# A change to a kernel

A Trainium2 kernel in raw Bass. Each change is traced through the code before it is run; then its result is given, and at the end why.

## The inputs

From the reference program:

~~~python
kernel_name = 'mk_gps_d2_gnn_r16_a26f34'
~~~

The reference program's inputs, by name, type and shape:

~~~text
x: float32 [3125, 256]
src: int32 [100000]
dst: int32 [100000]
edge_weight: float32 [100000]
L0_gnn_W_self: float32 [256, 256]
L0_gnn_W_neighbor: float32 [256, 256]
L0_gnn_bias: float32 [256]
L0_mix_W_qkv: float32 [256, 768]
L0_mix_b_qkv: float32 [768]
L0_mix_W_out: float32 [256, 256]
L0_mix_b_out: float32 [256]
L0_ffn_W1: float32 [256, 1024]
L0_ffn_b1: float32 [1024]
L0_ffn_Wg: float32 [1024, 8]
L0_ffn_bg: float32 [8]
L0_ffn_Wd: float32 [8, 1024, 256]
L0_ffn_bd: float32 [8, 256]
L1_gnn_weight: float32 [256, 256]
L1_gnn_bias: float32 [256]
L1_mix_Wq: float32 [256, 256]
L1_mix_bq: float32 [256]
L1_mix_Wk: float32 [256, 256]
L1_mix_bk: float32 [256]
L1_mix_Wv: float32 [256, 256]
L1_mix_bv: float32 [256]
L1_mix_Wo: float32 [256, 256]
L1_mix_bo: float32 [256]
L1_mix_W1: float32 [256, 1024]
L1_mix_b1: float32 [1024]
L1_mix_W2: float32 [1024, 256]
L1_mix_b2: float32 [256]
L1_mix_ln1_g: float32 [256]
L1_mix_ln1_b: float32 [256]
L1_mix_ln2_g: float32 [256]
L1_mix_ln2_b: float32 [256]
L1_ffn_Wg: float32 [256, 8]
L1_ffn_bg: float32 [8]
L1_ffn_W1: float32 [8, 256, 512]
L1_ffn_b1: float32 [8, 512]
L1_ffn_W2: float32 [8, 512, 256]
L1_ffn_b2: float32 [8, 256]
~~~

## The kernel

This version passes the check below. Parts that the changes do not touch are left out, as marked.

~~~python
import math
from contextlib import ExitStack
import concourse.bass as bass
from concourse import mybir
F32 = mybir.dt.float32
BF16 = mybir.dt.bfloat16
I32 = mybir.dt.int32
ALU = mybir.AluOpType
ACT = mybir.ActivationFunctionType
AX = mybir.AxisListType
N, E, D = 3125, 100000, 256
B = 125
NB = N // B
# ... lines 14 to 20 stand in the diff
H0, E0 = 1024, 8
# ... lines 22 to 28 left out
NS = NB // G
HALVES = ((0, 3 * B), (3 * B, G * B))
PT = 2 * B
MAXP = -(-N // PT)
CAP = N + PT
TAIL = G * B + PT
AB, P0 = 4, 9
AP = 4
ALL = tuple(range(GR))
LO, HI = ALL[:GR // 2], ALL[GR // 2:]
MID = {"rows": ((0, LO),), "heads": ((0, HI),), "norm": ((1, LO),), "hidden": ((1, HI),),
       "aggs": ((2, ALL),), "elu": ((3, LO),), "ranks": ((3, HI),)}
LAST = {"heads": ((0, ALL),), "norm": ((1, ALL),), "sums": ((2, ALL),)}
CSR = {3: (0,), 4: (1, 2), 5: (3, 4)}
NQ, NL = NS + 1, 3
ds = bass.ds
def take(eng, sem, n=1):
    eng.wait_ge(sem, n)
    eng.sem_clear(sem)
class Chain:
    def __init__(self, eng, sem):
        self.eng, self.sem, self.n = eng, sem, 0
# ... lines 51 to 54 left out
    def restart(self):
        if self.n:
            self.eng.sem_clear(self.sem)
        self.n = 0
def program(nc, a, out):
    ctx = ExitStack()
    with ctx:
        def sb(name, shape, dt=F32):
            return ctx.enter_context(nc.sbuf_tensor(name, shape, dt))
        def sem(name):
            return ctx.enter_context(nc.semaphore(name))
        def pair(name):
            return [sem(name + "0"), sem(name + "1")]
# ... lines 68 to 73 stand in the diff
        rows_a = nc.dram_tensor("rows_a", (N, 2 * D), F32).ap()
        rows_b = nc.dram_tensor("rows_b", (N, 3 * D), F32).ap()
        agg_rows0 = nc.dram_tensor("agg_rows0", (N, D), F32).ap()
        agg_rows1 = nc.dram_tensor("agg_rows1", (N, D + 1), F32).ap()
        rows_x = nc.dram_tensor("rows_x", (N, D), F32).ap()
        sorted_in = nc.dram_tensor("sorted_in", (E0 * CAP, D + 1), F32).ap()
        marks = nc.dram_tensor("marks", (4, D), F32).ap()
        expert_rows = nc.dram_tensor("expert_rows", (N, D), F32).ap()
        tile_min = nc.dram_tensor("tile_min", (TR, TC), F32).ap()
# ... lines 83 to 89 stand in the diff
        base = sb("base", [B, NB])
# ... lines 91 to 108 left out
        dst_tail = sb("dst_tail", [B, 1])
# ... lines 110 to 123 stand in the diff
        p_tab = sb("p_tab", [B, NB])
        ids_next, ids_held = sb("ids_next", [B, 2]), sb("ids_held", [B, 2])
        ids_cur = sb("ids_cur", [B, 2], I32)
# ... lines 127 to 139 left out
        adj = [w_adj[0:B, NB * 128 * i:NB * 128 * (i + 1)].rearrange("p (c d) -> p c d", c=NB) for i in range(2)]
# ... lines 141 to 143 left out
        w_h = sb("w_h", [128, KC, H0])
# ... lines 145 to 156 stand in the diff
        kvd = sb("kvd", [128, KC, 132])
# ... lines 158 to 168 left out
        def cut(at, n, parts=B):
            return arena[0:parts, at:at + n]
        row_a = cut(0, 2560).rearrange("p (i n) -> p i n", i=G)
        row_b = cut(2560, 3840).rearrange("p (i n) -> p i n", i=G)
        x1, f_out = (cut(n, 1280).rearrange("p (i n) -> p i n", i=G) for n in (6400, 8965))
# ... lines 174 to 185 left out
        n_big = cut(6400, 6400).rearrange("p (b d) -> p b d", b=NB)
        y_big = xg[0:B, 0:NB, 0:D]
# ... lines 188 to 196 stand in the diff
        b_tmp = agg_t[:, 0:D]
        agg_s = cut(10245, G * (D + 1)).rearrange("p (i n) -> p i n", i=G)
        kvf = cut(17800, 512, 128)
# ... lines 200 to 228 left out
        seen_in = [sem(f"edge_windows_loaded{g}") for g in range(NS)]
# ... lines 230 to 239 stand in the diff
        tail_full, tail_free, tail_oh_full = sem("tail_rows_full"), sem("tail_free"), sem("tail_onehot_full")
        pool_s = sem("pool_steps")
        agg_full, agg_free = sem("agg_ps_full"), sem("agg_ps_free")
        t_act, t_free = pair("turned_ps_full"), pair("turned_ps_free")
        h_act, h_dve, h_free = pair("hidden_ps_full"), pair("proj_ps_full"), pair("hidden_ps_free")
        y_dve, y_free = pair("y_ps_full"), pair("y_ps_free")
# ... lines 246 to 268 left out
        yout_full, ids_full, ids_free = pair("results_full"), sem("next_ids_full"), sem("next_ids_free")
# ... lines 270 to 292 left out
        def flat(ap):
            return ap.rearrange("p a d -> p (a d)")
# ... lines 295 to 421 left out
        def _(pool):
# ... lines 423 to 458 left out
            pool.sem_inc(xf_full, 1)
            tiles = a["dst"].rearrange("(t e) -> t e", e=B)
            for b in range(NB):
                pool.indirect_dma_start(near_i[:, b, :], None, tiles,
                                        bass.IndirectOffsetOnAxis(ap=first_i[:, b:b + 1], axis=0)).then_inc(near_in, 16)
            take(pool, first_rows)
            for g in range(NS):
                for i in range(G):
                    b = G * g + i
                    pool.indirect_dma_start(
                        seen[g][:, i, :, :].rearrange("p a k -> p (a k)").bitcast(I32), None, a["windows"],
                        bass.IndirectOffsetOnAxis(ap=first_i[:, b:b + 1], axis=0)).then_inc(seen_in[g], 16)
            for j in range(2):
# ... lines 472 to 486 stand in the diff
                with pool.Fori(0, n) as c:
                    at = nc.s_assert_within(pool.snap(lo + c), 0, NT - 1,
                                            skip_runtime_bounds_check_because="a block's last tile lies inside the list")
                    take(pool, tail_free)
                    pool.dma_start(edge_tail[:, :], a["edges"][ds(at * B, B), :]).then_inc(tail_in, 16)
                    pool.wait_ge(tail_in, pool.snap((before + begin + c + 1) * 16))
# ... lines 493 to 527 left out
            def scatter(n, src):
                take(pool, pos_full)
                for k in range(n):
                    for i in range(G):
                        pool.indirect_dma_start(
                            sorted_in, bass.IndirectOffsetOnAxis(ap=pos_cur[:, k, i:i + 1], axis=0),
                            src[:, i, :], None).then_inc(scattered, 16)
            def zero_tails(layer):
                take(pool, tails_known)
                for e in range(E0):
                    tail = pool.value_load(tail_tab[0:1, e:e + 1], min_val=CAP * e, max_val=CAP * e + N - G * B)
                    pool.dma_start(sorted_in[ds(tail, TAIL), :].rearrange("(i p) d -> p i d", p=B),
                                   pad_rows[:, :].unsqueeze(1).to_broadcast([B, TAIL // B, D + 1])).then_inc(tails_stored, 16)
# ... lines 541 to 547 stand in the diff
                gather(0, b, feat0, 0)
            pool.wait_ge(graph_done, 1)
# ... lines 550 to 554 left out
            pool.wait_ge(rowx_free, 16)
# ... lines 556 to 565 stand in the diff
                gather(1, b, feat1, total)
            pool.wait_ge(graph_done, 2)
# ... lines 568 to 573 left out
        def _(pe):
            def mm(o, w, r, first, last, check=True):
                return pe.matmul(o, w, r, start=first, stop=last, skip_group_check=not check)
            def zero(ps, cols, start, stop):
                return mm(ps[:, 0:cols], zero_w[:, :], zero_r[:, 0:cols], start, stop, False)
# ... lines 579 to 590 left out
                    pe.sem_clear(t_full)
# ... lines 592 to 598 stand in the diff
            for r in range(KC):
                for c in range(KC):
                    last = turn(ps_y[0], 128 * (KC * r + c), wqkvs[:, r, 2 * D + 128 * c:2 * D + 128 * c + 128], 128)
            last.then_inc(w_prep_ps, 1)
            take(pe, w_prep)
            for r in range(KC):
                for c in range(KC):
                    mm(ps_y[1][:, D * r:D * r + D], t4f[:, 128 * (KC * r + c):128 * (KC * r + c) + 128],
                       wo[:, c, :], c == 0, c == KC - 1)
            for c in range(KC):
# ... lines 609 to 651 stand in the diff
                    with pe.Fori(0, n) as c:
                        take(pe, tail_oh_full)
                        pe.wait_ge(tail_full, pe.snap((before + begin + c + 1) * 16))
                        if layer == 0:
                            mm(ps_agg[0:B, 260:260 + NB], row_tail[:, :], col_tail[:, :], False, False, False)
# ... lines 657 to 672 stand in the diff
                    for half, (lo, hi) in enumerate(HALVES):
                        take(pe, h_free[half])
# ... lines 675 to 677 left out
                        last.then_inc(h_act[half], 1)
# ... lines 679 to 684 left out
            def ranks():
# ... lines 686 to 690 left out
                mm(ps_t[0][0:B, E0 * G:E0 * G + E0], ones[0:B, 0:B], cum[:, G - 1, :], True, True).then_inc(ps_full, 1)
# ... lines 692 to 728 left out
            for s in range(NS):
                take(pe, v_full)
                turn_rows(y)
                for i in range(G):
# ... lines 733 to 740 left out
                    last.then_inc(y_dve[i % 2], 1)
# ... lines 742 to 755 left out
            zero(ps_kv, 512, False, True).then_inc(sums_full, 1)
# ... lines 757 to 759 left out
            mm(ps_t[0][:, 0:1], ones[0:B, :], covered[:, NB:NB + 1], True, True).then_inc(seen_ps, 1)
# ... lines 761 to 765 left out
            last.then_inc(y_dve[0], 1)
# ... lines 767 to 772 left out
            last.then_inc(y_dve[1], 1)
            pe.wait_ge(l_wh, 64)
# ... lines 775 to 781 stand in the diff
                    aggregate(q * 2 + j, j % 2, 0, 0)
            def layer0(s, more, final=False):
# ... lines 784 to 787 left out
                take(pe, v_full)
# ... lines 789 to 798 stand in the diff
                for i in range(G):
# ... lines 800 to 806 left out
            def project1(s):
                pe.wait_ge(nodes_full, s + 1)
                turn_rows(n_big[:, G * s:G * s + G, :])
                for i in range(G):
# ... lines 811 to 818 left out
                    last.then_inc(y_dve[i % 2], 1)
# ... lines 820 to 832 left out
            total = pe.value_load(cum_tab[0:1, NB:NB + 1], min_val=NB, max_val=MAXT * NB)
            for s in range(NS):
                project1(s)
# ... lines 836 to 843 stand in the diff
            aggregate(NQ - 1, (NQ - 1) % 2, 1, total)
# ... lines 845 to 847 left out
            def mixer(b, plan):
# ... lines 849 to 860 left out
                for i in range(G):
# ... lines 862 to 865 left out
                    last.then_inc(y_dve[i % 2], 1)
# ... lines 867 to 874 left out
                for i in range(G):
# ... lines 876 to 878 left out
                    last.then_inc(y_dve[i % 2], 1)
# ... lines 880 to 905 left out
        def _(act):
            chain = Chain(act, act_s)
            def copy_turned(n):
                for i in range(G):
# ... lines 910 to 912 left out
                    act.sem_inc(t_free[i % 2], 1)
# ... lines 914 to 921 left out
            def units(slot, n, b, func):
                for j in range(n):
                    for half, (lo, hi) in enumerate(HALVES):
                        take(act, h_act[half])
                        last = act.activation(ht[:, slot + j, lo:hi], ps_h[half][:, 0:hi - lo], func, bias=b(j))
                        if j < n - 1 or half == 0:
                            last.then_inc(h_free[half], 1)
                chain(last)
# ... lines 930 to 949 stand in the diff
                chain.restart()
            def keep_slots(groups):
                for g in groups:
                    for i in range(G):
                        n = G * g + i
# ... lines 955 to 961 stand in the diff
                    act.sem_inc(slot_used, 1)
# ... lines 963 to 966 left out
            def experts(layer, n, b):
                def copy_pair():
# ... lines 969 to 971 left out
                    act.sem_inc(t_free[0], 1)
# ... lines 973 to 1013 left out
                keep_slots(CSR.get(s, ()))
# ... lines 1015 to 1035 stand in the diff
                copy_turned(4)
                agg(1, LO)
# ... lines 1038 to 1061 left out
            with act.Fori(0, NS - 2) as s:
# ... lines 1063 to 1068 stand in the diff
                root(sd[:, :])
                messages(s)
            with act.Fori(0, NS) as s:
# ... lines 1072 to 1086 stand in the diff
                beside("rows", b, plan)
# ... lines 1088 to 1121 left out
        def _(dve):
# ... lines 1123 to 1127 left out
            def each(op, full, free):
                for i in range(G):
                    take(dve, full[i % 2])
                    last = op(i)
                    if i < G - 1:
                        last.then_inc(free[i % 2], 1)
                chain(last)
                dve.sem_inc(free[(G - 1) % 2], 1)
# ... lines 1136 to 1231 left out
            chain(dve.memset(st2[:, :], 0.0))
# ... lines 1233 to 1264 stand in the diff
                with dve.Fori(0, n):
# ... lines 1266 to 1271 left out
                    if layer == 0:
# ... lines 1273 to 1281 left out
                        ts(oh_tail[:, :], iota, dst_tail[:, 0:1], w_tail,
                           ALU.is_equal, ALU.mult).then_inc(tail_oh_full, 1)
                    else:
                        ts(oh_tail[:, :], iota, dst_tail[:, 0:1], None, ALU.is_equal).then_inc(tail_oh_full, 1)
# ... lines 1286 to 1304 left out
            def make_slots(groups):
                chain.restart()
                for g in groups:
# ... lines 1308 to 1324 left out
                    chain(tt(f3, f1, part(3), ALU.subtract))
# ... lines 1326 to 1335 stand in the diff
                take(dve, seen_ps)
                chain(ts(flag[:, 0:1], ps_t[0][:, 0:1], float(E), None, ALU.is_equal))
                dve.sem_inc(t_free[0], 1)
# ... lines 1339 to 1343 left out
                chain(dve.tensor_copy(tail_n[:, :], n_f[:, :]))
# ... lines 1345 to 1351 stand in the diff
            def running(masks):
# ... lines 1353 to 1362 left out
            def attend0(s, more):
                take(dve, xa_in, 32)
                dve.sem_inc(v_full, 1)
                for i in range(G):
                    take(dve, h_dve[i % 2])
                    tt(row_b[:, i, 0:512], ps_h[i % 2][0:B, :], bias0[:, 0:512], ALU.add).then_inc(h_free[i % 2], 1)
# ... lines 1369 to 1373 left out
                    if i < G - 1:
                        last.then_inc(y_free[i % 2], 1)
                chain(last)
                dve.sem_inc(y_free[0], 1)
# ... lines 1378 to 1403 left out
                dve.sem_inc(t_free[0], 1)
# ... lines 1405 to 1415 left out
            for c in range(KC):
                last = ts(kvf[:, D * c:D * c + D], ps_kv[:, D * c:D * c + D], st2[:, c:c + 1], 1.0 / math.sqrt(N),
# ... lines 1418 to 1424 stand in the diff
            dve.sem_inc(y_free[0], 1)
# ... lines 1426 to 1428 left out
            dve.sem_inc(y_free[1], 1)
            take(dve, rowa_free, 16)
# ... lines 1431 to 1444 stand in the diff
                chain(tt(lg[:, :, :], pr, cnt[:, :].unsqueeze(1).to_broadcast([B, G, E0]), ALU.add))
                chain(tt(cnt[:, :], cnt[:, :], ps_t[0][0:B, E0 * G:E0 * G + E0], ALU.add))
                dve.sem_inc(t_free[0], 1)
# ... lines 1448 to 1470 left out
            def experts(layer):
                for e in range(E0):
                    trips = dve.value_load(pair_tab[0:1, e:e + 1], min_val=1, max_val=MAXP)
                    first = dve.value_load(before_tab[0:1, e:e + 1], min_val=e, max_val=2 * N // PT + e)
                    dve.wait_ge(w_full[e % 2], loads(layer, e))
                    chain.restart()
                    with dve.Fori(0, trips) as t:
# ... lines 1478 to 1480 left out
                        for i in range(2):
                            dve.wait_ge(y_landed[layer][i], dve.snap((first + t + 1) * 16))
# ... lines 1483 to 1485 left out
                            dve.sem_inc(y_free[i], 1)
# ... lines 1487 to 1489 left out
                    if layer == 1 or e == E0 - 1:
                        for i in range(2):
                            dve.wait_ge(y_landed[layer][i], dve.snap((first + trips + 1) * 16))
# ... lines 1493 to 1495 left out
                dve.sem_inc(ids_free, 1)
# ... lines 1497 to 1516 stand in the diff
                landed = s * (16 * G) + 16
                dve.wait_ge(scattered, landed if isinstance(s, int) else dve.snap(landed))
# ... lines 1519 to 1527 stand in the diff
                chain(tt(lg[:, :, :], pg, bg_bc[:, :].unsqueeze(1).to_broadcast([B, G, 8]), ALU.add))
                dve.sem_inc(t_free[0], 1)
# ... lines 1530 to 1535 left out
                chain(tt(lt[:, :, :], lt[:, :, :], wide(st[:, 3, :]), ALU.mult))
# ... lines 1537 to 1550 stand in the diff
                h, n = h_big[:, at, :], n_big[:, at, :]
# ... lines 1552 to 1560 left out
            def project1(s):
                take(dve, k4_used)
                dve.memset(v1[:, :, :, 128:129], 1.0)
                for i in range(G):
                    take(dve, h_dve[i % 2])
                    tt(row_a[:, i, :], ps_h[i % 2][0:B, :], bias1[:, 0:512], ALU.add).then_inc(h_free[i % 2], 1)
# ... lines 1567 to 1569 left out
                    if i < G - 1:
                        last.then_inc(y_free[i % 2], 1)
                chain(last)
                dve.sem_inc(y_free[0], 1)
# ... lines 1574 to 1585 left out
                chain.restart()
# ... lines 1587 to 1592 stand in the diff
            root()
# ... lines 1594 to 1610 left out
            for h in range(4):
                p = slice(DH * h, DH * h + DH)
                kv = ps_kv[p, 0:258].rearrange("p (c n) -> p c n", c=KC)
# ... lines 1614 to 1635 stand in the diff
                beside("rows", s, plan)
                for i in range(G):
# ... lines 1638 to 1645 left out
                    if i < G - 1:
                        last.then_inc(h_free[i % 2], 1)
                chain(last)
                dve.sem_inc(h_free[0], 1)
# ... lines 1650 to 1664 left out
            def graph(s, plan):
# ... lines 1666 to 1673 left out
                chain(last)
# ... lines 1675 to 1681 stand in the diff
                dve.sem_inc(act_in, 1)
# ... lines 1683 to 1688 left out
                landed = s * (32 * G) + 16 * (NB + 1)
                dve.wait_ge(scattered, landed if isinstance(s, int) else dve.snap(landed))
# ... lines 1691 to 1697 left out
                dve.sem_inc(t_free[0], 1)
# ... lines 1699 to 1720 left out
def edge_rows(dst, src, weight):
    import numpy as np
    edges = np.stack([np.ascontiguousarray(v).view(np.int32) for v in (dst, src, weight)], axis=1)
    after = np.tile(np.array([[-1, 0, 0]], np.int32), (SL, 1))
    at = np.arange(0, E + 1, WS)[:, None] + np.arange(SL)[None, :]
# ... lines 1726 to 1744 left out
~~~

## The check

Each version is built for the chip and then run in the instruction-level simulator with its race detector on. The run must end, and the outputs must be finite and agree with the reference within bounds. A version can fail by a data race, a semaphore race, a deadlock, NaN or inf, wrong values, a read of memory that it has not written, or a refusal by the build. The simulator fills memory that was never written with NaN and refuses most reads of bytes that still belong to an earlier tile. The race detector takes semaphore waits and drains, with what follows from them, as order. Queue order serves between TensorE's matmuls and transposes, except in the row-tile case below; on another engine it does not order a compute instruction's write after an earlier compute instruction's read, whatever the distance. It also counts as data races, when nothing orders them, two engines on one PSUM bank and 32-partition quadrant, reads included; two matmuls from different row tiles of one tiling mode into one bank and quadrant; and two Pool instructions in which different Q7 cores both read or both write the same 16 partitions, the cores being counted from each operand's start partition. A wait on an engine's compute instruction covers its earlier compute instructions. Most reads of SBUF or PSUM bytes last written under another tensor's name are refused, padding included.

## Change 1, to the kernel above

~~~diff
--- before.py
+++ after.py
@@ -14,7 +14,8 @@
 KC = D // 128
 NT = E // B
 TR, TC = 100, NT // 100
-GR, GJ = 4, 8
+GR, GJ = 4, 16
+QJ = 4
 SL, WS = 64, 4
 HW = 2 * NB
 MAXT = NT
@@ -68,6 +69,7 @@
         banks = [ctx.enter_context(nc.psum_tensor(f"bank{i}", [128, 512], F32)) for i in range(8)]
         ps_agg, ps_kv = banks[0], banks[7]
         ps_t, ps_h, ps_y = banks[1:3], banks[3:5], banks[5:7]
+        ps_adj = (banks[7], banks[6])
         ps_u = (banks[3], banks[4], banks[2], banks[7])
         feat0 = nc.dram_tensor("feat0", (N, D), F32).ap()
         feat1 = nc.dram_tensor("feat1", (N, D), F32).ap()
@@ -83,7 +85,8 @@
         tile_max = nc.dram_tensor("tile_max", (TR, TC), F32).ap()
         block_lo = nc.dram_tensor("block_lo", (NB, 1), I32).ap()
         block_n = nc.dram_tensor("block_n", (NB, 1), I32).ap()
-        slots = nc.dram_tensor("slots", (NB * 128, 5 * SL), BF16).ap()
+        slots = nc.dram_tensor("slots", (NB * 128, 3 * SL), F32).ap()
+        counts = nc.dram_tensor("counts", (N, NB * 128), BF16).ap()
         ident = sb("ident", [128, 128])
         iota_all = sb("iota_all", [128, B])
         iota = iota_all[0:B, :]
@@ -110,14 +113,12 @@
         src_tail = sb("src_tail", [B, 4])
         xg = sb("xg", [B, NB + 1, D + 1])
         oh_tail, row_tail, col_tail = sb("oh_tail", [B, B]), sb("row_tail", [B, B]), sb("col_tail", [B, NB])
-        row_hot = sb("row_hot", [128, GR, B * 2 * GJ], BF16)
-        col_hot = sb("col_hot", [128, GR, HW * 2 * GJ], BF16)
-        row_hots = [row_hot[:, k, :].rearrange("p (r j) -> p r j", j=2 * GJ) for k in range(GR)]
-        col_hots = [col_hot[:, k, :].rearrange("p (c j) -> p c j", j=2 * GJ) for k in range(GR)]
+        row_hot = sb("row_hot", [128, 2, GJ, B])
+        count_a = sb("count_a", [128, NB * 64])
         ident_b = sb("ident_b", [128, 128], BF16)
         col_no = sb("col_no", [128, HW])
         covered, flag, first_f, first_i = (
-            sb("covered", [B, NB + 1]), sb("flag", [128, 3]), sb("first_f", [B, 3, NB]), sb("first_i", [B, NB], I32))
+            sb("covered", [B, NB + 1]), sb("flag", [128, 2]), sb("first_f", [B, 3, NB]), sb("first_i", [B, NB], I32))
         id_half = sb("id_half", [B, NB])
         inv_out = sb("inv_out", [B, NB])
         pos_cur = sb("pos_cur", [B, 2, G], I32)
@@ -145,12 +146,9 @@
         w_x = sb("w_x", [128, 8 * D])
         wqkvs = w_x[:, :].rearrange("p (c n) -> p c n", c=KC)
         w2m = w_x[:, :].rearrange("p (j n) -> p j n", j=JF)
-        wqkv1 = sb("wqkv1", [128, KC, 3 * D])
-        hot_tab = wqkv1[:, :, :].rearrange("p c n -> p (c n)")
-        row_no = hot_tab[:, 0:500].bitcast(BF16).rearrange("p (r j) -> p r j", j=GJ)
-        col_nos = hot_tab[:, 500:900].bitcast(BF16).rearrange("p (c j) -> p c j", j=2 * GJ)
-        slot_cur = [hot_tab[:, 900 + 160 * i:1060 + 160 * i].bitcast(BF16).rearrange("p (a j) -> p a j", j=SL)
-                    for i in range(2)]
+        w_qc = sb("w_qc", [128, NB * 64])
+        wqkv1 = w_qc[:, 0:KC * 3 * D].rearrange("p (c n) -> p c n", c=KC)
+        count_cur = [t[0:B, :].bitcast(BF16).rearrange("p (c d) -> p c d", c=NB) for t in (count_a, w_qc)]
         wn = sb("wn", [128, KC, D])
         wo = sb("wo", [128, KC, D])
         kvo = sb("kvo", [128, KC, D])
@@ -188,9 +186,9 @@
         slot_src = cut(15360, G * 5 * 3 * SL // 2).bitcast(BF16).rearrange("p (i a k) -> p i a k", i=G, a=5)
         t_near = cut(15360 - NT, NT)
         slot_f = [cut(10245 + G * SL * i, G * SL).rearrange("p (i k) -> p i k", i=G) for i in range(4)]
-        slot_out = [cut(11530 + 160 * i, 160, 128).bitcast(BF16) for i in range(2)]
-        wcol = [cut(2560 + 1200 * k, 1200, 128) if k < 3 else cut(8965, 1200, 128) for k in range(GR)]
-        wcol_hots = [w.bitcast(BF16).rearrange("p (n c j) -> p n c j", n=3, j=2 * GJ) for w in wcol]
+        slot_out = [cut(11530 + 192 * i, 192, 128) for i in range(2)]
+        slot_cur = [cut(8965 + 192 * i, 192, 128).rearrange("p (a j) -> p a j", j=SL) for i in range(2)]
+        col_hot = [cut(2560 + 1600 * k, 1600, 128).rearrange("p (j n) -> p j n", j=GJ) for k in range(2)]
         deg_all = cut(17800, NB * HW).rearrange("p (b n) -> p b n", b=NB)
         q1 = cut(2560, 1280).rearrange("p (i n) -> p i n", i=G)
         agg_t = sb("agg_t", [B, D + 1])
@@ -230,10 +228,12 @@
         slot_made, slot_used, slot_stored = sem("slots_made"), sem("slots_turned"), pair("slots_stored")
         all_seen, seen_ps = sem("edges_counted"), sem("edges_counted_ps")
         slot_in, slot_free = pair("slots_loaded"), pair("slots_used")
-        adj_ps_full, adj_ps_free = sem("adjacency_ps_full"), sem("adjacency_ps_free")
-        hot_full = [sem(f"hot_full{k}") for k in range(GR)]
-        hot_free = [sem(f"hot_free{k}") for k in range(GR)]
-        xf_full, graph_done, numbers_made = sem("features0_loaded"), sem("graph_summed"), sem("hot_numbers_made")
+        adj_ps_full, adj_ps_free = pair("adjacency_ps_full"), pair("adjacency_ps_free")
+        hot_full, hot_free = pair("hot_full"), pair("hot_free")
+        count_full, count_used, count_stored = pair("counts_full"), pair("counts_used"), pair("counts_stored")
+        counts_kept, count_in = sem("all_counts_stored"), pair("counts_loaded")
+        adj_in, adj_used = pair("adjacency_in"), pair("adjacency_used")
+        xf_full, graph_done, tables_free = sem("features0_loaded"), sem("graph_summed"), sem("projections_done")
         l_w1 = sem("w_qkv1_loaded")
         w_prep, w_prep_ps = sem("weights_prepared"), sem("weights_prepared_ps")
         tail_in, tail_known = sem("tail_edges_loaded"), sem("tail_edges_known")
@@ -472,15 +472,28 @@
                 pool.wait_ge(slot_stored[j], 16 * ((NB + 1 - j) // 2))
             pool.wait_ge(tables_loaded, 64)
             pool.wait_ge(feat0_stored, 80)
-            def slots_in(layer, b):
-                g = layer * NB + b
-                if g >= 2:
+            def slots_in(b):
+                if b >= 2:
                     take(pool, slot_free[b % 2])
                 pool.dma_start(slot_cur[b % 2].rearrange("p a j -> p (a j)"),
                                slots[b * 128:b * 128 + 128, :]).then_inc(slot_in[b % 2], 16)
+            def counts_in(b):
+                pool.dma_start(flat(count_cur[b % 2]), counts[b * B:b * B + B, :]).then_inc(count_in[b % 2], 16)
+            def adjacency_in(b):
+                pool.wait_ge(count_in[b % 2], 16 * (b // 2 + 1))
+                if b >= 2:
+                    take(pool, adj_used[b % 2])
+                pool.tensor_copy(adj[b % 2], count_cur[b % 2]).then_inc(adj_in[b % 2], 1)
+                if b + 2 < NB:
+                    if b >= 2:
+                        pass
+                    pool.wait_ge(adj_in[b % 2], 1)
+                    counts_in(b + 2)
             def gather(layer, b, feat, before):
-                if b + 2 < NB:
-                    slots_in(layer, b + 2)
+                if layer == 0 and b + 2 < NB:
+                    slots_in(b + 2)
+                if layer == 1 and b + 1 < NB:
+                    adjacency_in(b + 1)
                 lo = pool.value_load(lo_tab[0:1, b:b + 1], min_val=0, max_val=NT - 1)
                 n = pool.value_load(tail_n[0:1, b:b + 1], min_val=1, max_val=MAXT)
                 begin = pool.value_load(cum_tab[0:1, b:b + 1], min_val=0, max_val=MAXT * NB)
@@ -541,7 +554,7 @@
                 pool.wait_ge(tails_stored, 16 * E0 * (layer + 1))
             pool.wait_ge(tabs_ready, 1)
             for b in range(2):
-                slots_in(0, b)
+                slots_in(b)
             for b in range(NB):
                 if b >= P0 + AB and (b - P0) % AB == 0:
                     scatter(1, y_ids)
@@ -556,10 +569,12 @@
             pool.dma_start(h_big, by_part(rows_x)).then_inc(rowx_in, 16)
             expert_results(0)
             pool.wait_ge(msg_stored, 16 * NS)
-            take(pool, numbers_made)
             total = pool.value_load(cum_tab[0:1, NB:NB + 1], min_val=NB, max_val=MAXT * NB)
-            for b in range(2):
-                slots_in(1, b)
+            pool.wait_ge(counts_kept, 1)
+            counts_in(0)
+            take(pool, tables_free)
+            counts_in(1)
+            adjacency_in(0)
             for b in range(NB):
                 if b > NQ + AP and (b - NQ - 1) % AP == 0:
                     scatter(2, r_ids)
@@ -592,7 +607,7 @@
             def at(k, i):
                 return t4[:, k, B * i:B * i + B]
             pe.wait_ge(const_full, 1)
-            for s in hot_free + [tail_free, agg_free] + t_free + h_free + y_free:
+            for s in hot_free + [adj_ps_free[1], tail_free, agg_free] + t_free + h_free + y_free:
                 pe.sem_inc(s, 1)
             pe.wait_ge(l_w0, 112)
             take(pe, w_prep)
@@ -609,43 +624,46 @@
                 last = mm(ps_t[0][0:B, 0:D], bv_rows[:, c, :], wo[:, c, :], c == 0, c == KC - 1)
             last.then_inc(w_prep_ps, 1)
             take(pe, w_prep)
-            def adjacency(layer, k, half):
-                if half == 0:
-                    take(pe, hot_full[k])
-                take(pe, adj_ps_free)
-                for i in range(GJ):
-                    j = GJ * half + i
-                    if layer == 0:
-                        mm(ps_agg[0:B, 260:260 + HW], row_hots[k][:, :, j], col_hots[k][:, :, j], False, False, False)
-                    for n in range((3, 1)[layer]):
-                        col = col_hots[k] if layer else wcol_hots[k][:, n, :, :]
-                        last = mm(ps_kv[0:B, HW * i:HW * i + HW], row_hots[k][:, :, j], col[:, :, j],
-                                  n == 0, n == (2, 0)[layer])
-                last.then_inc(adj_ps_full, 1)
-                if half == 1:
-                    zero(ps_agg, 16, False, False).then_inc(hot_free[k], 1)
+            def adjacency(k, q):
+                x, y = row_hot[:, k % 2, :, :], col_hot[k % 2]
+                if q == 0:
+                    take(pe, hot_full[k % 2])
+                take(pe, adj_ps_free[q % 2])
+                for i in range(QJ):
+                    last = mm(ps_adj[q % 2][0:B, 2 * HW * i:2 * HW * i + 2 * HW], x[:, QJ * q + i, :], y[:, QJ * q + i, :],
+                              True, True)
+                last.then_inc(adj_ps_full[q % 2], 1)
+                if q == GJ // QJ - 1:
+                    zero(ps_agg, 16, False, False).then_inc(hot_free[k % 2], 1)
             def open_sums():
                 take(pe, agg_free)
-                zero(ps_agg, 260 + HW, True, False)
-            def first_adjacency(layer):
+                zero(ps_agg, 260 + NB, True, False)
+            def first_adjacency():
+                take(pe, y_free[1])
                 open_sums()
                 for k in ALL:
-                    for half in range(2):
-                        adjacency(layer, k, half)
+                    for q in range(GJ // QJ):
+                        adjacency(k, q)
             def aggregate(b, par, layer, before, groups=ALL, first=False, last=False):
                 cols = D + layer
                 if groups[0] == 0:
                     if not first:
                         open_sums()
-                    if last:
-                        take(pe, adj_ps_free)
+                    if layer == 1:
+                        take(pe, adj_in[par])
+                    elif last:
+                        for n in range(2):
+                            take(pe, adj_ps_free[n])
+                        pe.sem_inc(y_free[1], 1)
                 for k in groups:
-                    for half in range(2):
-                        g = 2 * k + half
-                        if not last:
-                            adjacency(layer, k, half)
-                        for c in range(3 * g, NB if g == 2 * GR - 1 else 3 * g + 3):
+                    for q in range(GJ // QJ):
+                        g = k * (GJ // QJ) + q
+                        if layer == 0 and not last:
+                            adjacency(k, q)
+                        for c in range(NB * max(g - 1, 0) // 15, NB * g // 15):
                             mm(ps_agg[0:B, 0:cols], adj[par][:, c, 0:B], xg[:, c, 0:cols], False, False, False)
+                if layer == 1 and groups[-1] == GR - 1:
+                    zero(ps_agg, 16, False, False).then_inc(adj_used[par], 1)
                 if groups[-1] == GR - 1:
                     begin = pe.value_load(cum_tab[0:1, ds(b, 1)], min_val=0, max_val=MAXT * NB)
                     n = pe.value_load(tail_n[0:1, ds(b, 1)], min_val=1, max_val=MAXT)
@@ -657,16 +675,16 @@
                         mm(ps_agg[0:B, 0:cols], oh_tail[:, :], xg[:, NB, 0:cols], False, False, False).then_inc(tail_free, 1)
                     if last:
                         zero(ps_agg, 16, False, False).then_inc(graph_done, 1)
-                    zero(ps_agg, 260 + HW, False, True).then_inc(agg_full, 1)
+                    zero(ps_agg, 260 + NB, False, True).then_inc(agg_full, 1)
             def turn_slots(groups):
                 for g in groups:
                     take(pe, slot_made)
                     for i in range(G):
                         take(pe, agg_free)
                         for n in range(5):
-                            o = ps_agg[:, SL * n:SL * n + SL]
-                            mm(o, slot_src[:, i, n, SL:3 * SL], ident_b[0:B, 0:SL], True, False)
-                            last = mm(o, slot_src[:, i, n, 0:2 * SL], ident_b[0:B, SL:2 * SL], False, True)
+                            o = ps_agg[:, SL * min(n, 2):SL * min(n, 2) + SL]
+                            mm(o, slot_src[:, i, n, SL:3 * SL], ident_b[0:B, 0:SL], n < 3, False)
+                            last = mm(o, slot_src[:, i, n, 0:2 * SL], ident_b[0:B, SL:2 * SL], False, n in (0, 1, 4))
                         last.then_inc(agg_full, 1)
             def hidden(w):
                 for j in range(w.shape[2] // 128):
@@ -775,7 +793,7 @@
             pe.wait_ge(l_l1, 16 * 4)
             pe.wait_ge(tabs_ready, 2)
             pe.wait_ge(xf_full, 16)
-            first_adjacency(0)
+            first_adjacency()
             aggregate(0, 0, 0, 0, first=True)
             with pe.Fori(0, P0 // 2) as q:
                 for j in (1, 2):
@@ -789,10 +807,10 @@
                 turn_rows(agg_s, row_a[:, :, D:2 * D])
                 for i in range(G):
                     turned(i)
-                    take(pe, y_free[i % 2])
+                    take(pe, y_free[0])
                     for k, w in enumerate((wn, wn, kvo, kvo)):
-                        last = mm(ps_y[i % 2][0:B, 0:D], at(k, i), w[:, k % 2, :], k == 0, k == 3)
-                    last.then_inc(y_dve[i % 2], 1)
+                        last = mm(ps_y[0][0:B, 0:D], at(k, i), w[:, k % 2, :], k == 0, k == 3)
+                    last.then_inc(y_dve[0], 1)
                 agg(1)
                 take(pe, v_full)
                 turn_rows(y)
@@ -836,8 +854,7 @@
             zero(ps_kv, 258, False, True).then_inc(sums_full, 1)
             pe.wait_ge(l_c, 16 * 7)
             pe.wait_ge(msg_full, NS)
-            first_adjacency(1)
-            aggregate(0, 0, 1, total, first=True)
+            aggregate(0, 0, 1, total)
             with pe.Fori(0, NQ // 2 - 1) as q:
                 for j in (1, 2):
                     aggregate(q * 2 + j, j % 2, 1, total)
@@ -930,20 +947,32 @@
                 act.sem_inc(h_free[1], 1)
                 act.sem_inc(ht_full[slot // 4], 1)
                 chain.restart()
-            def keep_adjacency(par, groups=ALL):
+            def keep_adjacency(par, groups=ALL, new=False):
+                wide = lambda t, g: t.rearrange("p c (h j) -> p j h c", h=2)[:, QJ * g:QJ * g + QJ, :, :]
+                if groups[0] == 0 and not new:
+                    take(act, count_stored[par], 16)
+                    take(act, count_used[par])
                 for k in groups:
-                    for half in range(2):
-                        g = 2 * k + half
-                        take(act, adj_ps_full)
-                        o = adj[par].rearrange("p c (h j) -> p j h c", h=2)[:, GJ * g:GJ * g + GJ, :, :]
-                        act.activation(o, ps_kv[0:B, 0:HW * GJ].rearrange("p (j h c) -> p j h c", j=GJ, h=2),
-                                       ACT.Copy).then_inc(adj_ps_free, 1)
+                    for q in range(GJ // QJ):
+                        g = k * (GJ // QJ) + q
+                        take(act, adj_ps_full[q % 2])
+                        ps = ps_adj[q % 2][0:B, 0:2 * HW * QJ].rearrange("p (j k h c) -> p j k h c", j=QJ, k=2, h=2)
+                        act.activation(wide(adj[par], g), ps[:, :, 0, :, :], ACT.Copy)
+                        last = act.activation(wide(count_cur[par], g), ps[:, :, 1, :, :], ACT.Copy)
+                        if g < 15:
+                            last.then_inc(adj_ps_free[q % 2], 1)
+                if groups[-1] == GR - 1:
+                    chain(last)
+                    act.sem_inc(adj_ps_free[1], 1)
+                    act.sem_inc(count_full[par], 1)
+            def keep_counts(b, par):
+                act.dma_start(counts[ds(b * B, B), :], flat(count_cur[par])).then_inc(count_stored[par], 16)
             def keep_aggregate(b, ap):
                 cols = ap.shape[1]
                 take(act, agg_full)
                 take(act, aggt_free, 16)
                 if cols == D:
-                    act.activation(deg_all[:, ds(b, 1), :].rearrange("p b n -> p (b n)"), ps_agg[0:B, 260:260 + HW], ACT.Copy)
+                    act.activation(deg_all[:, ds(b, 1), 0:NB].rearrange("p b n -> p (b n)"), ps_agg[0:B, 260:260 + NB], ACT.Copy)
                 chain(act.activation(agg_t[:, 0:cols], ps_agg[0:B, 0:cols], ACT.Copy))
                 act.sem_inc(agg_free, 1)
                 act.dma_start(ap[ds(b * B, B), :], agg_t[:, 0:cols]).then_inc(aggt_free, 16)
@@ -955,7 +984,7 @@
                         take(act, agg_full)
                         if n >= 2:
                             act.wait_ge(slot_stored[n % 2], 16 * (n // 2))
-                        chain(act.activation(slot_out[n % 2], ps_agg[:, 0:5 * SL], ACT.Copy))
+                        chain(act.activation(slot_out[n % 2], ps_agg[:, 0:3 * SL], ACT.Copy))
                         act.sem_inc(agg_free, 1)
                         act.dma_start(slots[128 * n:128 * n + 128, :], slot_out[n % 2]).then_inc(slot_stored[n % 2], 16)
                     chain.restart()
@@ -1015,21 +1044,23 @@
             keep_slots(CSR[NS])
             root(st2[:, 0:2])
             act.wait_ge(l_b1, 16)
-            def graph_rows(n, ap):
-                keep_adjacency(0)
-                keep_adjacency(1)
-                keep_aggregate(0, ap)
-                with act.Fori(0, n) as q:
-                    for j in (1, 2):
-                        keep_adjacency((j + 1) % 2)
-                        keep_aggregate(q * 2 + j, ap)
-            graph_rows(P0 // 2, agg_rows0)
+            for b in range(2):
+                keep_adjacency(b, new=True)
+                keep_counts(b, b)
+            keep_aggregate(0, agg_rows0)
+            with act.Fori(0, P0 // 2) as q:
+                for j in (1, 2):
+                    keep_adjacency((j + 1) % 2)
+                    keep_counts(q * 2 + j + 1, (j + 1) % 2)
+                    keep_aggregate(q * 2 + j, agg_rows0)
             step_ready()
             def layer0(s, more, last=False):
                 def agg(i, groups=ALL):
                     if i < more:
                         if not (last and i == more - 1):
                             keep_adjacency((P0 + i + 1) % 2, groups)
+                            if groups[-1] == GR - 1:
+                                keep_counts(s * AB + P0 + i + 1, (P0 + i + 1) % 2)
                         if groups[-1] == GR - 1:
                             keep_aggregate(s * AB + P0 + i, agg_rows0)
                 agg(0)
@@ -1063,6 +1094,9 @@
                 layer0(s, AB)
             layer0(NS - 2, AB, True)
             layer0(NS - 1, 0)
+            for i in range(2):
+                take(act, count_stored[i], 16)
+            act.sem_inc(counts_kept, 1)
             root(inv_out[:, :])
             experts(0, J0, lambda e, j: b1_col[:, j:j + 1])
             for s in range(NS):
@@ -1072,15 +1106,12 @@
                 project1(s)
             act.wait_ge(l_c, 16 * 7)
             act.wait_ge(l_l1, 16 * 4)
-            graph_rows(NQ // 2 - 1, agg_rows1)
-            keep_adjacency(NQ % 2)
-            keep_aggregate(NQ - 1, agg_rows1)
+            with act.Fori(0, NQ) as q:
+                keep_aggregate(q, agg_rows1)
             def beside(stage, b, plan, part=None):
                 for j, groups in plan.get(stage, ()):
                     half = len(groups) // 2
                     groups = groups if part is None else (groups[:half], groups[half:])[part]
-                    if not (plan is LAST and j == NL - 1):
-                        keep_adjacency((j + 1) % 2, groups)
                     if groups[-1] == GR - 1:
                         keep_aggregate(b + j, agg_rows1)
             def mixer(b, plan):
@@ -1233,32 +1264,36 @@
             dve.sem_inc(w_prep, 1)
             dve.sem_inc(xa_used, 1)
             chain.restart()
-            def onehots(b, layer, groups=ALL):
-                if not isinstance(b, tuple):
-                    b = (b // 2, b % 2)
-                chain.restart()
-                cur = slot_cur[b[1]]
+            def onehots(half, par, groups):
+                chain.restart()
+                cur = slot_cur[par]
                 for k in groups:
-                    take(dve, hot_free[k])
+                    take(dve, hot_free[k % 2])
                     if k == 0:
-                        landed = (b[0] + 1 + layer * ((NB + 1 - b[1]) // 2)) * 16
-                        dve.wait_ge(slot_in[b[1]], landed if isinstance(landed, int) else dve.snap(landed))
-                    j0 = 2 * GJ * k
-                    for h in range(2):
-                        tt(row_hots[k][:, :, GJ * h:GJ * h + GJ], row_no,
-                           cur[:, 1, j0 + GJ * h:j0 + GJ * h + GJ].unsqueeze(1).to_broadcast([128, B, GJ]), ALU.is_equal)
-                    last = tt(col_hots[k], col_nos,
-                              cur[:, 0, j0:j0 + 2 * GJ].unsqueeze(1).to_broadcast([128, HW, 2 * GJ]), ALU.is_equal)
-                    if layer == 0:
+                        landed = (half + 1) * 16
+                        dve.wait_ge(slot_in[par], landed if isinstance(landed, int) else dve.snap(landed))
+                    j0 = GJ * k
+                    src = [cur[:, n, j0:j0 + GJ].unsqueeze(2) for n in range(3)]
+                    tt(row_hot[:, k % 2, :, :], iota_all[:, :].unsqueeze(1).to_broadcast([128, GJ, B]),
+                       src[1].to_broadcast([128, GJ, B]), ALU.is_equal)
+                    chain(tt(col_hot[k % 2][:, :, HW:], col_no[:, :].unsqueeze(1).to_broadcast([128, GJ, HW]),
+                             src[0].to_broadcast([128, GJ, HW]), ALU.is_equal))
+                    last = tt(col_hot[k % 2][:, :, 0:HW], col_hot[k % 2][:, :, HW:], src[2].to_broadcast([128, GJ, HW]), ALU.mult)
+                    if k < GR - 1:
+                        last.then_inc(hot_full[k % 2], 1)
+                    else:
                         chain(last)
-                        for n in range(3):
-                            last = tt(wcol_hots[k][:, n, :, :], col_hots[k],
-                                      cur[:, 2 + n, j0:j0 + 2 * GJ].unsqueeze(1).to_broadcast([128, HW, 2 * GJ]), ALU.mult)
-                    last.then_inc(hot_full[k], 1)
-                    if k == GR - 1:
-                        chain(dve.tensor_copy(flag[0:1, 2:3], flag[0:1, 0:1]))
-                        dve.sem_inc(slot_free[b[1]], 1)
-                chain.restart()
+                        dve.sem_inc(hot_full[k % 2], 1)
+                        dve.sem_inc(slot_free[par], 1)
+                chain.restart()
+            def out_degrees(b, par):
+                take(dve, count_full[par])
+                chain(dve.tensor_reduce(deg_all[:, ds(b, 1), NB:].rearrange("p b n -> p (b n)"), count_cur[par], AX.X, ALU.add))
+                dve.sem_inc(count_used[par], 1)
+                chain.restart()
+            def graph_ahead(half, par, b):
+                onehots(half, par, HI)
+                out_degrees(b, 1 - par)
             def tails(b, layer):
                 n = dve.value_load(tail_n[0:1, ds(b, 1)], min_val=1, max_val=MAXT)
                 chain.restart()
@@ -1326,10 +1361,6 @@
                     chain(dve.tensor_copy(part(4), f3))
                     dve.sem_inc(slot_made, 1)
                     chain.restart()
-            def numbers():
-                dve.tensor_copy(row_no, iota_all[:, :].unsqueeze(2).to_broadcast([128, B, GJ]))
-                chain(dve.tensor_copy(col_nos, col_no[:, :].unsqueeze(2).to_broadcast([128, HW, 2 * GJ])))
-                chain.restart()
             def dense_or_tails():
                 chain(dve.tensor_reduce(covered[:, NB:NB + 1], covered[:, 0:NB], AX.X, ALU.add))
                 dve.sem_inc(all_seen, 1)
@@ -1345,7 +1376,7 @@
                 chain(dve.memset(cum_f[:, :], 0.0))
                 chain(dve.tensor_tensor_scan(cum_f[:, 1:NB + 1], ones[0:1, 0:NB], n_f[:, :], 0.0, ALU.mult, ALU.add))
                 chain(dve.tensor_copy(cum_tab[:, :], cum_f[:, :]))
-                numbers()
+                chain.restart()
                 dve.sem_inc(tabs_ready, 2)
             def wide(t):
                 return t.unsqueeze(2).to_broadcast([B, G, 8])
@@ -1418,7 +1449,7 @@
                           ALU.mult, ALU.mult)
             chain(last)
             dve.sem_inc(v_full, 1)
-            dve.sem_inc(adj_ps_free, 1)
+            dve.sem_inc(adj_ps_free[0], 1)
             dense_or_tails()
             take(dve, y_dve[0])
             chain(dve.tensor_copy(t4f, ps_y[0][:, :]))
@@ -1431,14 +1462,16 @@
             dve.sem_inc(rowa_used, 1)
             dve.wait_ge(l_wh, 64)
             dve.wait_ge(l_l1, 16 * 4)
-            onehots(0, 0)
-            onehots(1, 0)
+            onehots(0, 0, ALL)
+            onehots(0, 1, LO)
+            graph_ahead(0, 1, 0)
             tails(0, 0)
-            onehots(2, 0)
+            onehots(1, 0, LO)
             with dve.Fori(0, P0 // 2) as q:
                 for j in (1, 2):
+                    graph_ahead(q + (j + 1) // 2, (j + 1) % 2, q * 2 + j)
                     tails(q * 2 + j, 0)
-                    onehots((q + (j + 2) // 2, j % 2), 0)
+                    onehots(q + (j + 2) // 2, j % 2, LO)
             def positions(s, masks):
                 take(dve, ps_full)
                 pr = ps_t[0][0:B, 0:E0 * G].rearrange("p (i e) -> p i e", i=G)
@@ -1497,20 +1530,20 @@
                 if layer == 0:
                     dve.sem_inc(sorted_done, 1)
             def layer0(s, more, last=False):
-                def tail(i):
+                def hots(i):
                     if i < more:
+                        if not (last and i == more - 1):
+                            graph_ahead(s * (AB // 2) + (P0 + i + 1) // 2, (P0 + i + 1) % 2, s * AB + P0 + i)
                         tails(s * AB + P0 + i, 0)
-                def hots(i, groups=ALL):
-                    if i < more and not (last and i >= more - 2):
-                        onehots((s * (AB // 2) + (P0 + i + 2) // 2, (P0 + i) % 2), 0, groups)
-                tail(0)
+                        if not (last and i >= more - 2):
+                            onehots(s * (AB // 2) + (P0 + i + 2) // 2, (P0 + i) % 2, LO)
                 hots(0)
                 take(dve, rowa_in, 32)
                 dve.sem_inc(v_full, 1)
                 if not more:
                     ends()
                 take(dve, rowx_free, 16)
-                each(lambda i: tt(x1[:, i, :], ps_y[i % 2][0:B, 0:D], row_a[:, i, 0:D], ALU.add), y_dve, y_free)
+                each(lambda i: tt(x1[:, i, :], ps_y[0][0:B, 0:D], row_a[:, i, 0:D], ALU.add), y_dve[:1] * 2, y_free[:1] * 2)
                 dve.sem_inc(rowx_full, 1)
                 if not isinstance(s, int) or s < NS - 1:
                     dve.sem_inc(rowa_used, 1)
@@ -1519,9 +1552,7 @@
                 dve.tensor_copy(y_ids[:, :, D], id_tab[:, ds(s * G, G)])
                 norm(y, x1)
                 dve.sem_inc(v_full, 1)
-                tail(1)
                 hots(1)
-                tail(2)
                 hots(2)
                 take(dve, ps_full)
                 pg = ps_t[0][0:B, 0:8 * G].rearrange("p (i e) -> p i e", i=G)
@@ -1537,14 +1568,12 @@
                 first_max(lt[:, :, :], gate[:, :, :])
                 running(gate)
                 dve.sem_inc(v_full, 1)
-                tail(3)
+                hots(3)
                 chain(tt(lu[:, :, :], lt[:, :, :], gate[:, :, :], ALU.mult))
                 chain(dve.tensor_reduce(st[:, 0, :], lu[:, :, :], AX.X, ALU.add))
                 chain(dve.tensor_copy(p_tab[:, ds(s * G, G)], st[:, 0, :]))
                 chain(dve.tensor_copy(lu[:, :, :], gate[:, :, :]))
-                hots(3, LO)
                 positions(s, (lu[:, :, :],))
-                hots(3, HI)
                 chain.restart()
             def nodes1(s):
                 at = slice(G * s, G * s + G)
@@ -1587,6 +1616,7 @@
             with dve.Fori(0, NS - 2) as s:
                 layer0(s, AB)
             layer0(NS - 2, AB, True)
+            out_degrees(NB - 1, (NB - 1) % 2)
             layer0(NS - 1, 0)
             chain(dve.tensor_reduce(inv_out[:, :], deg_all.rearrange("p b (h c) -> p c (b h)", h=2), AX.X, ALU.add))
             chain(ts(inv_out[:, :], inv_out[:, :], 1.0, None, ALU.max))
@@ -1614,22 +1644,16 @@
                 dve.tensor_copy(kvd[p, :, DH * h:DH * h + DH], kv[:, :, DH * h:DH * h + DH])
                 last = dve.tensor_copy(kvd[p, :, 128 + h:129 + h], kv[:, :, 128:129])
             chain(last)
-            dve.sem_inc(adj_ps_free, 1)
-            numbers()
-            dve.sem_inc(numbers_made, 1)
-            onehots(0, 1)
-            onehots(1, 1)
+            dve.sem_inc(tables_free, 1)
+            chain.restart()
             for b in range(NQ):
                 tails(b, 1)
-                onehots(b + 2, 1)
             dve.wait_ge(l_c, 16 * 7)
             dve.wait_ge(l_bc, 16 * 7)
             def beside(stage, s, plan):
                 for j, groups in plan.get(stage, ()):
                     if groups[-1] == GR - 1:
                         tails(s * AP + NQ + j, 1)
-                    if plan is MID or j < NL - 2:
-                        onehots((s * (AP // 2) + NQ // 2 + (j + 2) // 2, j % 2), 1, groups)
             def mixer(s, plan):
                 take(dve, rowb_in, 16)
                 dve.sem_inc(v_full, 1)
@@ -1675,7 +1699,6 @@
                 dve.sem_inc(v_full, 1)
                 for j, groups in plan.get("aggs", ()):
                     tails(s * AP + NQ + j, 1)
-                    onehots((s * (AP // 2) + NQ // 2 + (j + 2) // 2, j % 2), 1, groups)
                 each(lambda i: tt(row_a[:, i, 0:D], ps_y[i % 2][0:B, 0:D], bc[:, 0, :], ALU.add), y_dve, y_free)
                 dve.sem_inc(aggs_used, 1)
                 chain(ts(row_a[:, :, D:2 * D], row_a[:, :, 0:D], 0.0, None, ALU.min))
~~~

### Trace

1. The diff, hunk by hunk.
 - Constants: GJ 8 to 16, new QJ = 4.
 - PSUM: `ps_adj` = banks 7 and 6 (bank 6 is `ps_y[1]`).
 - DRAM: `slots` becomes F32 with 3*SL columns; `counts` is new.
 - SBUF: `row_hot` F32 [128, 2, 16, 125], `count_a`, and `w_qc`, which holds `wqkv1` and one `count_cur` view.
 - Arena: `slot_out`, `slot_cur` and `col_hot` get new cuts.
 - Semaphores: pairs for adj_ps, hot, count, adj_in and adj_used, plus `counts_kept` and `tables_free`.
 - Pool: layer 1 reloads stored counts and casts them into `adj`.
 - PE: adjacency in quarters, only in layer 0; layer 0's projection uses `ps_y[0]` only.
 - ACT: copies weighted adjacency and counts, and stores the counts.
 - DVE: new `onehots`, `out_degrees`, `graph_ahead`; layer 1 one-hots removed.

2. Space and shapes. `row_hot` is 2*16*125*4 = 16000 bytes, as was the old 4*125*16*2. `col_hot` loses 6400 and `count_a` gains 25*64*4 = 6400. `w_qc` grows 256 over 6144, and `flag` loses 4. Growth is 252 bytes. A quarter writes 4*100 = 400 columns, inside the 512 of a bank. `col_hot` spans 2560..5760, inside the old `wcol` range 2560..6160. `slot_cur` spans 8965..9349, inside the old fourth `wcol`.

3. `turn_slots`. Does the three-part weight sum survive? Columns are `SL * min(n, 2)`, and start is set only for n < 3. Parts 3 and 4 accumulate onto columns 128..191 after part 2's start. Starts for n = 1 and 2 clear the bank's bits only after the earlier groups have ended. ACT then copies 192 columns to F32. This is sound.

4. Adjacency banks. `first_adjacency` takes `y_free[1]`, which DVE raised after its copy from bank 6. `adj_ps_free[0]` starts from DVE's increment after the kv reads, `[1]` from the PE's own setup list. Each trip takes the free semaphore and writes four products; ACT takes full and copies twice. For g < 15 the increment rides on the second copy; at g = 15 `chain(last)` precedes `act.sem_inc(adj_ps_free[1], 1)`. At `last` the PE takes both and raises `y_free[1]`. Layer 0's projection takes only `y_free[0]`, matched by `y_dve[:1] * 2, y_free[:1] * 2`; five trips alternate correctly. Some layer 0 lines (800 to 806) are left out.

5. Could the PE read `adj` before ACT finishes it? The chunk range `NB * max(g - 1, 0) // 15` is empty at g = 0, gives c = 0 at g = 1, and c = 23, 24 at g = 15. The g = 1 chunk follows `take(pe, adj_ps_free[1])`, raised by the preceding block's g = 15. So the copies have landed, and all 25 chunks are covered.

6. Hot buffers and order. Block b = 0 runs k = 0..3, with k = 2 taking `hot_free[0]` from k = 0. For b = 2q+j, `graph_ahead` serves block b+1: j = 1 gives half q+1, parity 0; j = 2 gives half q+1, parity 1. Both agree. In layer 0, i = 0, s = 0: tail 9, block 10 at half 5 parity 0, block 11 at half 5 parity 1. At the end tail 22 makes the LO of 24, tail 23 its HI, and tail 24 only tails, with `out_degrees(NB - 1, ...)` after. While the PE holds at k = 2 of `agg(1)`, ACT has finished LO and can serve the norm, after which DVE makes HI. No cycle is visible.

7. Counts. `count_cur` is full: j = 0..63, two halves, 25 columns. The order is `take(act, count_stored[par], 16)`, `take(act, count_used[par])`, copy, chain, store. `out_degrees` takes `count_full` and raises `count_used`. These alternate strictly, since each next increment needs the preceding take. Degrees from counts go to columns NB.. and tail degrees to 0..NB, summed together in `inv_out`. `keep_aggregate` ends in a chain restart, so the loop values repeat properly.

8. `w_qc` reuse. Block 23's counts are stored from `w_qc`, and that store is taken only before `counts_kept`. The line loading `wqkv1` and its waits are left out, so no verdict rests on this. Going back the other way, `counts_in(1)` follows `take(pool, tables_free)`, raised after DVE consumed layer 1's sums.

9. Layer 1 Pool path, at `adjacency_in(0)`. Pool waits for count_in[0] >= 16, then runs `pool.tensor_copy(adj[b % 2], count_cur[b % 2]).then_inc(adj_in[b % 2], 1)`. Since 2 < 25 it next runs `pool.wait_ge(adj_in[b % 2], 1)` and `counts_in(2)`. The wait is meant to see the copy finish before the DMA overwrites `count_cur[0]`.

10. Who else touches `adj_in[0]`? The PE's `aggregate` runs `take(pe, adj_in[par])`, a wait for 1 followed by `sem_clear`. One increment therefore serves two waiting engines, and one of them clears it. Is the clear ordered after Pool's wait? The PE needs only the increment, which comes from the copy and not from Pool's wait. Before it the PE takes `agg_free`, raised by ACT. Nothing Pool does after its wait precedes the clear: `counts_in(2)` and the tail loads of block 0 are needed only later in the same `aggregate`. So the clear and Pool's wait are unordered.

11. Consequence by schedule. If the PE clears first, Pool finds 0 and waits for ever, since the next increment of `adj_in[0]` is Pool's own at block 2. If Pool passes first the run goes on, but the pair remains unordered. It recurs at b = 1 and every block up to 22. `adj_used` needs no such second waiter: the PE increments, Pool takes. The `if b >= 2: pass` beside the wait adds no order.

12. Remaining places. `count_in` is cumulative: 16*(b//2+1) with one DMA per parity outstanding, because `counts_in(b + 2)` follows the wait for count_in. Overwriting `adj` is guarded by `adj_used` from b = 2. The Pool copy has no PSUM operand, and both operands start at partition 0.

13. Weighing. Layer 0 traces cleanly where printed; the hidden `wqkv1` load is the only earlier risk. The unordered clear of `adj_in` against Pool's wait is present on every schedule, while the hang is only one outcome of it. A semaphore race should be reported first, in layer 1.

Verdict before the run: it fails with a semaphore race (chance of passing: 6 in 100).

### Result

The version failed with a semaphore race.

~~~text
SemaphoreRace: PE (I-9486) clears semaphore 154:adjacency_in0 from 1 to 0 and is not ordered after Pool (I-2858)'s wait for it >= 1, which this update can make false again: on hardware the wait may pass before that, after it, or never.
~~~

## Trying a fix

Step 10 found this. The message's semaphore 154, `adjacency_in0`, is `adj_in[0]`: PE's clear (I-9486) is the `sem_clear` inside `take(pe, adj_in[par])`, and Pool's I-2858 is the wait before `counts_in(b + 2)`. Pool needs a completion semaphore that only Pool clears.

~~~diff
--- before.py
+++ after.py
@@ -234,4 +234,5 @@
         counts_kept, count_in = sem("all_counts_stored"), pair("counts_loaded")
         adj_in, adj_used = pair("adjacency_in"), pair("adjacency_used")
+        adj_copied = sem("adjacency_copied")
         xf_full, graph_done, tables_free = sem("features0_loaded"), sem("graph_summed"), sem("projections_done")
         l_w1 = sem("w_qkv1_loaded")
@@ -484,9 +485,8 @@
                 if b >= 2:
                     take(pool, adj_used[b % 2])
-                pool.tensor_copy(adj[b % 2], count_cur[b % 2]).then_inc(adj_in[b % 2], 1)
+                pool.tensor_copy(adj[b % 2], count_cur[b % 2]).then_inc(adj_copied, 1)
+                take(pool, adj_copied)
+                pool.sem_inc(adj_in[b % 2], 1)
                 if b + 2 < NB:
-                    if b >= 2:
-                        pass
-                    pool.wait_ge(adj_in[b % 2], 1)
                     counts_in(b + 2)
             def gather(layer, b, feat, before):
~~~

Pool alone waits for and clears `adj_copied`, then raises `adj_in`, so PE is its only waiter. The copy precedes both PE's reads and the reload. From block 2 on, `adj_used` puts PE's clear before Pool's next increment. One semaphore is added, and no memory. The remaining risk is later layer 1 code that the first run never reached, especially left-out PE and mixer lines that share `w_adj` or `w_qc`. Chance of passing: 77 in 100.

The patched version passed the check.

The pass confirms the cure: a Pool-only `adj_copied` leaves PE the one waiter on `adj_in`. It is one simulator run and not a chip run. Later layer 1 code, which the forecast doubted partly from left-out lines, also passed. Pool now also waits for its copy at blocks 23 and 24, where `if b + 2 < NB:` used to skip the wait. No other place to mend shows in the printed lines.

## Why change 1 failed

The rule, from the message: a clear that can make a wait false again must be ordered after that wait. Before the change no `adj_in` existed: layer 1 built its adjacency on the PE, and ACT copied it under the `adj_ps_full` and `adj_ps_free` handshake, with no second waiter in the printed lines. A chip could hang too: the message allows that the wait never passes.

The trace in hindsight. The forecast was right, with the real cause, and step 10 decided it.

Step 10 has one false clause: "`counts_in(2)` and the tail loads of block 0 are needed only later in the same `aggregate`". `counts_in(2)` feeds block 2's copy, which the PE takes two `aggregate` calls later; the conclusion stands.

Step 11 is false where it says that the race recurs "at b = 1 and every block up to 22". Pool does run the wait up to b = 22, but `adjacency_in(b + 1)` stands in `gather` before the tail loads of block b, and the PE's `aggregate` of block b waits for work on those tails before the next call clears `adj_in`. Only block 0, whose `adjacency_in(0)` runs before the loop, is left without that order. The lines that raise `tail_full` are left out, and the message does not name the block.

The 252 bytes of growth and chunks 23 and 24 at g = 15 recount correctly.

Step 4 leaned on left-out lines for the copy from bank 6; step 8 says itself that the `wqkv1` load is left out. The patched version passes, which settles both doubts for the check. The trace named no second fault.

To carry over. When an engine is made to wait on a semaphore that another engine waits on and clears, check that the clear is ordered after the new wait. If nothing orders it, give each waiter its own semaphore, or let one engine wait first and then signal the other.
